# A change to a kernel

A Trainium2 kernel in raw Bass. Each change is traced through the code before it is run; then its result is given, and at the end why.

## The inputs

From the reference program:

~~~python
kernel_name = 'mk_conv_seq_d1_conv_nhwc768_a81cee'
_drawn_inputs = setup_inputs
def setup_inputs(seed: int = 0):
    np.random.seed(seed)
    _w = jnp.asarray
    def _rec_inputs():
        import jax
        import jax.numpy as jnp
        _gk = jax.random.key(seed)
        x = -4.65e-05 + 0.9999 * jax.random.normal(jax.random.fold_in(_gk, 1), (4, 128, 128, 768), jnp.float32)
        return x
    x = _rec_inputs()
    def _L0_conv_setup():
        import jax, jax.numpy as jnp
        import numpy as np
        B, H, W, C = (4, 128, 128, 768)
        NUM_BLOCKS = 8
        BLOCK = C // NUM_BLOCKS
        HSF = 1
        SCALE = 0.02
        LAMBD = 0.01
        HARD_FRAC = 1.0
        def softshrink(v, lambd):
            return jnp.where(v > lambd, v - lambd, jnp.where(v < -lambd, v + lambd, 0.0))
        key = jax.random.key(seed)
        ks = jax.random.split(key, 5)
        return {'x': jax.random.normal(ks[0], (B, H, W, C), dtype=jnp.float32), 'w1': SCALE * jax.random.normal(ks[1], (2, NUM_BLOCKS, BLOCK, BLOCK * HSF), dtype=jnp.float32), 'b1': SCALE * jax.random.normal(ks[2], (2, NUM_BLOCKS, BLOCK * HSF), dtype=jnp.float32), 'w2': SCALE * jax.random.normal(ks[3], (2, NUM_BLOCKS, BLOCK * HSF, BLOCK), dtype=jnp.float32), 'b2': SCALE * jax.random.normal(ks[4], (2, NUM_BLOCKS, BLOCK), dtype=jnp.float32)}
    _L0_conv_all = _L0_conv_setup()
    _L0_conv_in = {k: v for k, v in _L0_conv_all.items() if k in ('w1', 'b1', 'w2', 'b2', )}
    del _L0_conv_all
    return {
        "x": x,
        "L0_conv_w1": _L0_conv_in["w1"],
        "L0_conv_b1": _L0_conv_in["b1"],
        "L0_conv_w2": _L0_conv_in["w2"],
        "L0_conv_b2": _L0_conv_in["b2"],
    }
def setup_inputs(seed=0):
    import zlib
    import numpy as np
    out = dict(_drawn_inputs(seed))
    spreads = {}
    factors = {'L0_conv_b1': 8.0}
    for name, (base, spread) in spreads.items():
        noise = np.random.default_rng([zlib.crc32(name.encode()), seed]).standard_normal(out[name].shape)
        drawn = base * np.exp(spread * noise) if base else spread * noise
        out[name] = jnp.asarray(drawn.astype(out[name].dtype))
    for name, factor in factors.items():
        out[name] = (out[name] * factor).astype(out[name].dtype)
    return out
~~~

## The kernel

This version passes the check below. Parts that the changes do not touch are left out, as marked.

~~~python
from contextlib import ExitStack
import concourse.bass as bass
from concourse import mybir
ACT = mybir.ActivationFunctionType
ALU = mybir.AluOpType
F32 = mybir.dt.float32
F32R = mybir.dt.float32r
B, H, W, C = 4, 128, 128, 768
NB = 8
CB = C // NB
LAMBD = 0.01
HC = H // 2 + 1
HS = H // 2 - 1
HALF = 64
KW = W // 2 + 1
PAIRS = 2
STEPS = B * NB // PAIRS
BIG = 128
SMALL = 2 * CB - BIG
CUT = BIG - CB
CG = 4
LINE_SIZES = [CG] * 22 + [3, 2, 2, 1]
LINE_GROUPS = [(sum(LINE_SIZES[:i]), n) for i, n in enumerate(LINE_SIZES)]
NG = len(LINE_GROUPS)
assert sum(LINE_SIZES) == CB and NG % 2 == 0
RING = 5
# ... lines 27 to 42 stand in the diff
NU = len(GROUP_PAIRS)
EDGES = 1
PARTS = [(u, h) for u in range(NU) for h in range(-(-len(GROUP_PAIRS[u]) // 2))]
NP = len(PARTS)
LATE = 12
FOLD_ROWS = 10
FOLDS = -(-HALF // FOLD_ROWS)
# ... lines 50 to 55 stand in the diff
PIECES = HALF // LOAD_ROWS
STORES = 2 * len(STORE_AFTER)
COLS = {}
_at = 0
for _name, _n in (("fwd_w", W), ("fwd_w_odd", W), ("fwd_h", H), ("inv_h", H), ("inv_w_even", W), ("inv_w_odd", W),
                  ("merge_even", H), ("merge_odd", H)):
    COLS[_name] = (_at, _at + _n)
    _at += _n
TABLE = _at
FWD = 2 * W
MIX = {}
_at = 0
for _name, _n in (("w1_small_small", 2 * SMALL), ("w1_big", 2 * CB), ("w2_big", 2 * CB), ("w1_small_big", BIG),
                  ("w2_small", 2 * CB), ("b1", 2), ("b2", 2 * CB)):
    MIX[_name] = (_at, _at + _n)
    _at += _n
MIXED = _at
# ... lines 73 to 116 left out
def mixing_layout(w1, b1, w2, b2):
    import numpy as np
    w1, b1, w2, b2 = (np.asarray(a, dtype=np.float32) for a in (w1, b1, w2, b2))
    out = np.zeros((NB, 128, MIXED), np.float32)
    def part(name):
        a, b = MIX[name]
        return out[:, :, a:b]
    for name, w in (("w1_big", w1), ("w2_big", w2)):
# ... lines 125 to 127 left out
    for lo in (0, SMALL):
        rows = slice(lo, lo + SMALL)
        o = part("w1_small_big")
        o[:, rows, 0:CB], o[:, rows, CB:] = w1[1][:, CUT:], w1[0][:, CUT:, 0:CUT]
        o = part("w2_small")
        o[:, rows, 0:CB], o[:, rows, CB:] = w2[1][:, CUT:], w2[0][:, CUT:]
        part("w1_small_small")[:, rows, rows] = w1[0][:, CUT:, CUT:]
        part("b1")[:, rows, 1] = b1[1][:, CUT:]
# ... lines 136 to 138 left out
def build(nc, x, mix, table, out):
    with ExitStack() as ctx:
        def sb(name, shape, dt=F32):
# ... lines 142 to 168 stand in the diff
        cleared = sem("cleared")
        x_loaded = [[sem(f"x_loaded{p}_{i}") for i in range(PIECES)] for p in range(PAIRS)]
        stored = [sem(f"stored{p}") for p in range(PAIRS)]
# ... lines 172 to 180 left out
        line_done = sem("line_done")
        line_act = sem("line_act")
        line_dve = sem("line_dve")
# ... lines 184 to 202 left out
        shrunk = sem("shrunk")
        merge_done = sem("merge_done")
# ... lines 205 to 227 stand in the diff
        Z_BANK, BIG_BANK, SMALL_BANK, OUT_BANK = 0, 1, 3, 4
        E_BANK = OUT_BANK + 1
        ROW0_BANK = 4
        def line_bank(stage, g):
            return (g + ROW0_BANK + 1) % 8 if stage == 0 else g % 8
        def row_bank(g):
# ... lines 234 to 249 stand in the diff
            c, n = LINE_GROUPS[g]
            return ring[g % RING][:, 0:n, 0:127], xs[p][:, 1:128, c:c + n].rearrange("p h c -> p c h")
        def pack_moves(g, a=0, b=128):
            c, n = LINE_GROUPS[g]
            return ring[g % RING][:, 0:n, a:b], ydg[:, a:b, c:c + n].rearrange("p k c -> p c k")
        def spectrum(kw):
            if kw in (0, KW - 1):
                return yedge, (0 if kw == 0 else 2)
            return ydg, 2 * kw
        def evens(u):
            return [a for a, _ in GROUP_PAIRS[u]]
        def odds(u):
            return [b for _, b in GROUP_PAIRS[u] if b is not None]
# ... lines 263 to 276 left out
        def out_banks(u, h):
            bank = OUT_BANK + 2 * out_set(u, h)
            return slice(bank, bank + 2)
        def set_before(u, h):
            return max([part_at(*o) for o in PARTS[:part_at(u, h) - 1] if out_set(*o) == out_set(u, h)], default=0)
        def small_rows(u):
            return BIG if odds(u) else SMALL
        def odd_rows(g):
            return max(HG * g, 1), min(HG * g + HG, H // 2)
        def mirror(t, a, b):
            return t[:, H - a:H - b:-1, :]
        with nc.Block() as block:
            @block.sync
            def _(sp):
                sp.dma_start(tab[:, 0:FWD], table[:, 0:FWD]).then_inc(fwd_loaded, 16)
                def load_x(n, b, p):
                    src = x[bass.ds(b, 1), :, :, bass.ds(n * CB, CB)].rearrange("o h w c -> (o w) h c")
                    for i in range(PIECES):
                        a, e = i * LOAD_ROWS, (i + 1) * LOAD_ROWS
                        for lo, hi in ((a, e + (e == HALF)), (H + 1 - e, H + 1 - max(a, 1))):
                            sp.dma_start(xs[p][:, lo:hi, :], src[:, lo:hi, :]).then_inc(x_loaded[p][i], 16)
                def load_weights(n):
                    sp.dma_start(wts[:], mix[bass.ds(n, 1)].rearrange("o p c -> (o p) c")).then_inc(weights_loaded, 16)
                load_x(0, 0, 0)
                sp.dma_start(tab[:, FWD:TABLE], table[:, FWD:TABLE]).then_inc(table_loaded, 16)
                load_weights(0)
                load_x(0, 1, 1)
                def step(t, last):
                    for p in range(PAIRS):
                        q = t * PAIRS + p
                        if p == PAIRS - 1 and not last:
                            sp.wait_ge(shrunk, NP * q + NP)
                            load_weights((q + 1) // B)
                        b = q % B
                        dst = out[bass.ds(b, 1), :, :, bass.ds(q // B * CB, CB)].rearrange("o h w c -> (o w) h c")
# ... lines 312 to 318 stand in the diff
                            a = e
                        sp.wait_ge(stored[p], (t + 1) * 16 * STORES)
                        if not last:
                            load_x((q + PAIRS) // B, (q + PAIRS) % B, p)
                with sp.Fori(0, STEPS - 1) as t:
                    step(t, False)
                step(STEPS - 1, True)
            @block.tensor
# ... lines 327 to 332 stand in the diff
                    for g in range(NG):
                        bank = line_bank(0, g)
# ... lines 335 to 341 stand in the diff
                        pe.wait_ge(line_pack_sems[who], PACKED_A[who] * q + upto(packer_a, g, who))
                        for j in range(LINE_GROUPS[g][1]):
                            o = ps[:, bank, j * 128:(j + 1) * 128]
                            slot = ring[g % RING][:, j, :]
                            pe.matmul(o[0:HALF], slot[:, 0:HALF], mat("fwd_w"), start=True, stop=True)
                            mm = pe.matmul(o[HALF:127], slot[:, HALF:127], mat("fwd_w_odd"), start=True, stop=True)
                        mm.then_inc(line_done, 1)
# ... lines 349 to 355 stand in the diff
                            pe.wait_ge(tail_packed, RING * q + g + 1)
                        for j in range(LINE_GROUPS[g][1]):
# ... lines 358 to 366 stand in the diff
                    if h == 0 and u in (1, 2):
                        pe.wait_ge(zbig_ready, NP * q + part_at(u - 1, 0))
# ... lines 369 to 373 left out
                    for k, kw in enumerate([a for a, _ in pairs] + [b for _, b in pairs if b is not None]):
                        t, s = spectrum(kw)
                        mm = pe.matmul(ps[:, z_bank(u, h), k * H:(k + 1) * H],
                                       t[:, s:s + 2, :].rearrange("p k c -> p (k c)")[:, 0:BIG], mat("fwd_h"),
                                       start=True, stop=True)
                    mm.then_inc(zbig_done, 1)
                def fwd_small(q, u):
                    if u > 1:
                        pe.wait_ge(zbig_ready, NP * q + last_part(u))
                    for k, pair in enumerate(GROUP_PAIRS[u]):
                        for i, kw in enumerate(pair):
                            if kw is not None:
                                t, s = spectrum(kw)
                                mm = pe.matmul(ps[i * SMALL:(i + 1) * SMALL, z_bank(u, "small"), k * H:(k + 1) * H],
                                               t[:, s + 1, CUT:CB], mat("fwd_h"), start=True, stop=True)
                    mm.then_inc(zsmall_done, 1)
                def mix1_whole(q, u):
# ... lines 391 to 394 left out
                    n = len(evens(u)) * H
                    for i in range(halves(u)):
                        cols = slice(i * n, (i + 1) * n)
                        o = ps[:, BIG_BANK + i, 0:n]
# ... lines 399 to 404 left out
                    for i in range(halves(u)):
                        cols = slice(i * n, (i + 1) * n)
                        mm = pe.matmul(ps[:, BIG_BANK + i, 0:n], w1_parts(w1hi)[1], zlo[:, cols], start=False, stop=False)
                    mm.then_inc(split_read, 1)
                    r = small_rows(u)
                    o = ps[0:r, SMALL_BANK, 0:n]
                    hi, lo = (w1_parts(w)[0][0:r, 0:r] for w in (w1hi, w1lo))
# ... lines 412 to 415 left out
                def mix1_columns(q, u):
                    n = len(evens(u)) * H
                    for i in range(halves(u)):
                        mm = pe.matmul(ps[i * SMALL:(i + 1) * SMALL, SMALL_BANK, 0:n],
                                       mix_part("w1_big")[:, BIG:2 * CB], zbig[u % 2][:, i * n:(i + 1) * n],
                                       start=False, stop=True)
                    mm.then_inc(small_mixed, 1)
                def mix1_rows(q, u):
                    n = len(evens(u)) * H
                    hi, lo = w1_parts(w1hi)[2], w1_parts(w1lo)[2]
                    zh, zl = zsmall_hi[u % 2], zsmall_lo[u % 2]
                    for w, z, stop in ((lo, zh, False), (hi, zh, False), (hi, zl, True)):
                        for i in range(halves(u)):
                            half = slice(i * SMALL, (i + 1) * SMALL)
                            mm = pe.matmul(ps[:, BIG_BANK + i, 0:n], w[half], z[half, 0:n], start=False, stop=stop)
                    mm.then_inc(big_mixed, 1)
                def mix2_outputs(u, h):
                    for k in range(len(part_pairs(u, h))):
                        for i in range(halves(u)):
                            yield (ps[:, out_banks(u, h).start + i, k * 2 * CB:(k + 1) * 2 * CB], 2 * h + k, i, k == 0)
                def mix2_whole(q, u):
                    pe.wait_ge(hbig_ready, NU * q + u + 1)
                    n = len(evens(u))
                    for h in range(-(-n // 2)):
                        if set_before(u, h):
                            pe.wait_ge(bias_done, NP * q + set_before(u, h))
                        for o, pair, i, first in mix2_outputs(u, h):
                            k = i * n + pair
                            mm = pe.matmul(o, hbig[:, k * H:(k + 1) * H], mix_part("w2_big"),
                                           start=first, stop=False, skip_group_check=True)
                    mm.then_inc(hbig_read, 1)
                def mix2_rows(q, u):
                    pe.wait_ge(hsmall_ready, NU * q + u + 1)
                    for h in range(-(-len(evens(u)) // 2)):
                        for o, pair, i, _ in mix2_outputs(u, h):
                            half = slice(i * SMALL, (i + 1) * SMALL)
                            mm = pe.matmul(o, hsmall[half, pair * H:(pair + 1) * H], mix_part("w2_small")[half],
                                           start=False, stop=True, skip_group_check=True)
                        mm.then_inc(mix2_done, 1)
                def merge(q):
                    pe.wait_ge(shrunk, NP * q + part_at(EDGES, 0))
                    pe.wait_ge(bias_done, NP * q + part_at(NU - 3, 0))
                    o = ps[:, E_BANK, 0:2 * CB].rearrange("p (k c) -> p k c", k=2)
                    pe.matmul(o, mat("merge_even"), edge[:, :, 0:CB], start=True, stop=False)
                    pe.matmul(o, mat("merge_odd"), edge[:, :, CB:2 * CB], start=False, stop=True).then_inc(merge_done, 1)
                def keep_warm(q, n):
# ... lines 462 to 490 stand in the diff
                    for p in range(PAIRS):
# ... lines 492 to 498 stand in the diff
                            if it == 1 and p == 0:
                                pe.wait_ge(signs_set, t + 1)
# ... lines 501 to 524 left out
                        inverse_lines(q)
                        first_rows(q)
                        for g in range(1, NF):
                            rows(q, g)
            @block.scalar
            def _(act):
                def pack_lines(q, p, g):
                    if g >= RING:
                        act.wait_ge(line_done, lines_before(q, 0, g - RING) + 1)
                    act.copy(*line_pack_moves(p, g)).then_inc(line_packed_act, 1)
# ... lines 535 to 551 stand in the diff
                    act.wait_ge(row0_copied, q + 1)
                    act.dma_start(ydg[127:128, :, :], row0[:]).then_inc(row0_moved, 16)
                    act.dma_start(yedge[127:128, 0:4:2, :],
                                  row0[0:2]).then_inc(row0_moved, 16)
                def early_pack(q, g):
                    act.wait_ge(shrunk, NP * q + last_part(NU - 3))
# ... lines 558 to 563 stand in the diff
                    dst = zbig[u % 2][:, 0:m * n].rearrange("p (i n) -> p i n", i=m)[:, :, 2 * h * H:2 * h * H + k]
                    act.copy(dst, ps[:, z_bank(u, h), 0:m * k].rearrange("p (i n) -> p i n", i=m)).then_inc(zbig_ready, 1)
                def round_big(q, u):
# ... lines 567 to 569 left out
                    n = halves(u) * len(evens(u)) * H
                    act.copy(zhi[:, 0:n], zbig[u % 2][:, 0:n]).then_inc(zhi_ready, 1)
                def round_small(q, u):
# ... lines 573 to 575 left out
                    n, r = len(GROUP_PAIRS[u]) * H, small_rows(u)
                    act.copy(zsmall_hi[u % 2][0:r, 0:n],
                             ps[0:r, z_bank(u, "small"), 0:n]).then_inc(zsmall_hi_ready, 1)
                def relu(q, u):
                    n, r, m = len(evens(u)) * H, small_rows(u), halves(u)
# ... lines 581 to 584 left out
                    act.activation(hbig[:, 0:m * n].rearrange("p (i n) -> p i n", i=m),
                                   ps[:, BIG_BANK:BIG_BANK + m, 0:n], ACT.Relu, bias=b1[:, 0:1]).then_inc(hbig_ready, 1)
# ... lines 587 to 589 left out
                    act.activation(hsmall[0:r, 0:n], ps[0:r, SMALL_BANK, 0:n], ACT.Relu,
                                   bias=b1[0:r, 1:2]).then_inc(hsmall_ready, 1)
                def step(t, last):
# ... lines 593 to 599 stand in the diff
                            w = wts[CB:BIG, a:b].rearrange("p (i c) -> p i c", i=2)[:, :, 0:CB]
                            act.mul(w, w, -1.0)
                            a = MIX["w1_small_big"][0]
                            w = wts[:, a:a + 2 * BIG].rearrange("p (i c) -> p i c", i=2)[:, :, 0:CB]
# ... lines 604 to 610 stand in the diff
                                for h in range(2):
                                    if (it, h) in PARTS:
# ... lines 613 to 621 left out
                        act.copy(ydg[:, 0:2, :].rearrange("p k c -> p (k c)"),
                                 ps[:, E_BANK, 0:2 * CB]).then_inc(merged, 1)
                        for g in range(2, RING):
# ... lines 625 to 631 stand in the diff
                            for g in range(RING):
                                pack_lines(q + 1, 1 - p, g)
                act.wait_ge(cleared, 1)
# ... lines 635 to 640 stand in the diff
            @block.vector
            def _(dve):
                def fold(q, p, i):
                    a, b = fold_rows(i)
                    xp, xm = xs[p][:, a:b, :], mirror(xs[p], a, b)
                    if i == FOLDS - 1:
                        edges = xs[p][:, 0:HALF + 1:HALF, :]
                        dve.tensor_tensor(edges, edges, edges, ALU.add)
                    dve.tensor_tensor(xp, xp, xm, ALU.add).then_inc(pair_sums, 1)
                    dve.wait_ge(pair_sums, FOLDS * q + i + 1)
                    dve.scalar_tensor_tensor(xm, xm, -2.0, xp, ALU.mult, ALU.add).then_inc(pairs_folded, 1)
                def pack_lines(q, p, g):
                    dve.wait_ge(line_done, lines_before(q, 0, g - RING) + 1)
                    dve.tensor_copy(*line_pack_moves(p, g)).then_inc(line_packed_dve, 1)
# ... lines 655 to 682 stand in the diff
                    n = halves(u) * len(evens(u)) * H
                    dve.tensor_tensor(zlo[:, 0:n], zbig[u % 2][:, 0:n], zhi[:, 0:n], ALU.subtract).then_inc(zlo_ready, 1)
                    n, r = len(GROUP_PAIRS[u]) * H, small_rows(u)
                    dve.wait_ge(zsmall_hi_ready, NU * q + u + 1)
                    dve.tensor_tensor(zsmall_lo[u % 2][0:r, 0:n], ps[0:r, z_bank(u, "small"), 0:n],
                                      zsmall_hi[u % 2][0:r, 0:n], ALU.subtract).then_inc(zsmall_ready, 1)
                def shrink(q, u, h):
                    pairs, m = part_pairs(u, h), halves(u)
                    ne, at = len(pairs), part_at(u, h)
                    n = m * ne * 2 * CB
                    v, c = biased[at % 2][:, 0:n], clamped[:, 0:n]
                    def parts(t):
                        return t.rearrange("p (i k c) -> p i k c", i=m, c=2 * CB)
                    d = ps[:, out_banks(u, h), 0:ne * 2 * CB][:, 0:m].rearrange("p i (k c) -> p i k c", c=2 * CB)
                    b2 = mix_part("b2").rearrange("p (i k c) -> p i k c", i=1, k=1).broadcast_to([128, m, ne, 2 * CB])
                    dve.wait_ge(mix2_done, NP * q + at)
# ... lines 699 to 705 stand in the diff
                    dve.wait_ge(clamp_done, NP * q + at)
                    first = 0
                    if (u, h) == (EDGES, 0):
                        dve.tensor_tensor(edge[:], parts(v)[:, :, 0, :], parts(c)[:, :, 0, :], ALU.subtract)
                        first = 1
                    lo = 2 * pairs[first][0]
                    dst = ydg[:, lo:lo + 2 * m * (ne - first), :].rearrange("p (k i r) c -> p i k (r c)", i=m, r=2)
                    dve.tensor_tensor(dst, parts(v)[:, :, first:ne, :], parts(c)[:, :, first:ne, :],
                                      ALU.subtract).then_inc(shrunk, 1)
                def add_halves(q, p, g):
                    a, b = odd_rows(g)
                    xm = mirror(xs[p], a, b)
                    u, v = (ps[:, row_bank(g) + i, 0:HG * CB].rearrange("p (h c) -> p h c", c=CB) for i in (0, 1))
# ... lines 719 to 738 stand in the diff
                        dve.wait_ge(x_loaded[p][piece], times * 32)
                def fold_in(q, t, p, it):
                    for i in FOLD_IN[it]:
# ... lines 742 to 748 stand in the diff
                    remainder(q, 0)
                    remainder(q, 1)
                def step(t, last):
                    for p in range(PAIRS):
                        q = t * PAIRS + p
                        fold_next = not (last and p == PAIRS - 1)
# ... lines 755 to 763 left out
                                fold_in(q, t, p, it)
                        dve.wait_ge(merged, q + 1)
# ... lines 766 to 802 stand in the diff
    import numpy as np
    import concourse.bacc as bacc
# ... lines 805 to 809 left out
    args = [nc.dram_tensor(f"in_{name}", a.shape, mybir.dt.from_np(a.dtype), kind="ExternalInput").ap()
            for name, a in arrays.items()]
    out = nc.dram_tensor("out", (B, H, W, C), F32, kind="ExternalOutput").ap()
# ... lines 813 to 815 left out
~~~

## The check

Each version is built for the chip and then run in the instruction-level simulator with its race detector on. The run must end, and the outputs must be finite and agree with the reference within bounds. A version can fail by a data race, a semaphore race, a deadlock, NaN or inf, wrong values, a read of memory that it has not written, or a refusal by the build. The simulator fills memory that was never written with NaN and refuses most reads of bytes that still belong to an earlier tile. The race detector takes semaphore waits and drains, with what follows from them, as order. Queue order serves between TensorE's matmuls and transposes, except in the row-tile case below; on another engine it does not order a compute instruction's write after an earlier compute instruction's read, whatever the distance. It also counts as data races, when nothing orders them, two engines on one PSUM bank and 32-partition quadrant, reads included; two matmuls from different row tiles of one tiling mode into one bank and quadrant; and two Pool instructions in which different Q7 cores both read or both write the same 16 partitions, the cores being counted from each operand's start partition. A wait on an engine's compute instruction covers its earlier compute instructions. Most reads of SBUF or PSUM bytes last written under another tensor's name are refused, padding included.

## Change 1, to the kernel above

~~~diff
--- before.py
+++ after.py
@@ -27,16 +27,19 @@
 def packer_a(g):
     return "act" if g < RING + 2 or g % 3 == 2 else "dve"
 def packer_h(g):
-    return "act" if g < RING or g % 3 == 2 else "dve"
-def mover(stage, g):
-    if stage == 0 and g < 4:
+    if g < RING or g in (10, 16, 22):
         return "act"
-    return "dve" if g % 2 else "act"
+    return "dve" if g % 2 else "pool"
+def mover(g):
+    return "dve" if g >= 4 and g % 2 else "act"
 def upto(owner, g, who):
     return sum(owner(i) == who for i in range(g + 1))
 PACKED_A = {who: upto(packer_a, NG - 1, who) for who in ("act", "dve")}
-PACKED_H = {who: upto(packer_h, NG - 1, who) for who in ("act", "dve")}
-MOVED = {who: [upto(lambda g, s=s: mover(s, g), NG - 1, who) for s in (0, 1)] for who in ("act", "dve")}
+PACKED_H = {who: upto(packer_h, NG - 1, who) for who in ("act", "dve", "pool")}
+MOVED = {who: upto(mover, NG - 1, who) for who in ("act", "dve")}
+UNITS = [(g, g + 1) for g in range(0, 22, 2)] + [(g,) for g in range(22, NG)]
+NUNITS = len(UNITS)
+UNIT_OF = {g: i for i, unit in enumerate(UNITS) for g in unit}
 GROUP_PAIRS = ([[(6, 7), (8, 9), (10, 11), (12, 13)], [(0, 64), (14, 15), (16, 17), (18, 19)]]
                + [[(k + i, k + i + 1) for i in range(0, 8, 2)] for k in range(20, 60, 8)]
                + [[(60, 61), (62, 63)], [(2, 3), (4, 5)], [(1, None)]])
@@ -50,6 +53,10 @@
 FOLD_IN = {1: (0, 1, 2), 2: (3,), 3: (4,), 4: (5,), 5: (6,)}
 HG = 5
 NF = HC // HG
+PLAIN = 4
+HEAD = HG * PLAIN
+TAIL = H - HEAD
+POOL_MINUS = (5, 7, 9, 11)
 FIRST_LINES = 22
 STORE_AFTER = (1, 3, 5, 7, 9, 11, 12)
 LOAD_ROWS = 16
@@ -142,27 +149,42 @@
             return ctx.enter_context(nc.sbuf_tensor(name, shape, dt))
         def sem(name):
             return ctx.enter_context(nc.semaphore(name))
+        def base():
+            return -(-nc.sbuf_base // 32) * 32
+        def over(name, shape, dt, at, words):
+            return nc.alloc_sbuf_tensor_at(name, shape, dt, offset=at + 4 * words)
+        area = base()
+        sb("area", [128, TAIL * CB])
+        ylo = over("ylo", [128, TAIL, CB], F32R, area, 0)
+        ucopy = over("ucopy", [128, TAIL, CB], F32, area, 0)
+        zbig = [over(f"zbig{j}", [128, 8 * H], F32, area, 8 * H * j) for j in range(2)]
+        zhi = over("zhi", [128, 8 * H], F32R, area, 16 * H)
+        zlo = over("zlo", [128, 8 * H], F32R, area, 24 * H)
+        zsmall_hi = [over(f"zsmall_hi{j}", [128, 4 * H], F32R, area, (32 + 4 * j) * H) for j in range(2)]
+        zsmall_lo = [over(f"zsmall_lo{j}", [128, 4 * H], F32R, area, (40 + 4 * j) * H) for j in range(2)]
+        hbig = over("hbig", [128, 8 * H], F32, area, 48 * H)
+        hsmall = over("hsmall", [128, 4 * H], F32, area, 56 * H)
+        biased = [over(f"biased{j}", [128, 8 * CB], F32, area, 60 * H + 8 * CB * j) for j in range(2)]
+        clamped = over("clamped", [128, 8 * CB], F32, area, 60 * H + 16 * CB)
+        edge = over("edge", [128, 2, 2 * CB], F32, area, 60 * H + 24 * CB)
+        assert 60 * H + 28 * CB == TAIL * CB
+        tab_at = base()
         tab = sb("tab", [128, TABLE])
+        odd_lo = over("odd_lo", [128, W], F32R, tab_at, COLS["inv_w_odd"][0])
+        odd_hi = sb("odd_hi", [128, W], F32R)
+        even_hi = sb("even_hi", [128, W], F32R)
+        even_lo = sb("even_lo", [128, W], F32R)
         xs = [sb(f"x{p}", [W, H, CB]) for p in range(PAIRS)]
+        y_at = base()
         ydg = sb("ydg", [128, 128, CB])
+        yhi = over("yhi", [128, 128, CB], F32R, y_at, 0)
         yedge = sb("yedge", [128, 4, CB])
         row0 = sb("row0", [128, CB])
+        ring = [sb(f"ring{j}", [128, CG, 128]) for j in range(RING)]
+        w1hi = sb("w1hi", [128, 3 * BIG], F32R)
+        wts_at = base()
         wts = sb("wts", [128, MIXED])
-        zbig = [sb(f"zbig{j}", [128, 8 * H]) for j in range(2)]
-        zhi = sb("zhi", [128, 8 * H], F32R)
-        zlo = sb("zlo", [128, 8 * H], F32R)
-        zsmall_hi = [sb(f"zsmall_hi{j}", [128, 4 * H], F32R) for j in range(2)]
-        zsmall_lo = [sb(f"zsmall_lo{j}", [128, 4 * H], F32R) for j in range(2)]
-        w1hi = sb("w1hi", [128, 3 * BIG], F32R)
-        w1lo = sb("w1lo", [128, 3 * BIG], F32R)
-        hbig = sb("hbig", [128, 8 * H])
-        hsmall = sb("hsmall", [128, 4 * H])
-        shrink_or_v = sb("shrink_or_v", [128, 3 * 4 * 2 * CB])
-        biased = [shrink_or_v[:, j * 8 * CB:(j + 1) * 8 * CB] for j in range(2)]
-        clamped = shrink_or_v[:, 16 * CB:24 * CB]
-        ucopy = [shrink_or_v[:, j * HG * CB:(j + 1) * HG * CB].rearrange("p (h c) -> p h c", c=CB) for j in range(4)]
-        edge = sb("edge", [128, 2, 2 * CB])
-        ring = [sb(f"ring{j}", [128, CG, 128]) for j in range(RING)]
+        w1lo = over("w1lo", [128, MIXED], F32R, wts_at, 0)
         ps = ctx.enter_context(nc.psum_tensor("ps", [128, 8, 512], F32))
         fwd_loaded = sem("fwd_loaded")
         table_loaded = sem("table_loaded")
@@ -205,23 +227,31 @@
         merged = sem("merged")
         packed_act = sem("packed_act")
         packed_dve = sem("packed_dve")
+        packed_pool = sem("packed_pool")
         tail_packed = sem("tail_packed")
         u_done = sem("u_done")
         v_done = sem("v_done")
         uv_ready = sem("uv_ready")
-        plus_ready = sem("plus_ready")
-        y_ready = sem("y_ready")
+        y_plus = sem("y_plus")
+        batch_ready = [sem(f"batch_ready{i}") for i in range(len(STORE_AFTER))]
+        inv_hi_ready = sem("inv_hi_ready")
+        inv_lo_ready = sem("inv_lo_ready")
+        head_moved = sem("head_moved")
+        hi_moved = sem("hi_moved")
+        lo_moved = sem("lo_moved")
         line_pack_sems = {"act": line_packed_act, "dve": line_packed_dve}
-        pack_sems = {"act": packed_act, "dve": packed_dve}
+        pack_sems = {"act": packed_act, "dve": packed_dve, "pool": packed_pool}
         line_sems = {"act": line_act, "dve": line_dve}
         def mat(name):
             a, b = COLS[name]
             return tab[:, a:b]
         def w1_parts(t):
+            if t is w1lo:
+                return tuple(t[:, a:a + BIG] for a in (MIX[n][0] for n in ("w1_small_small", "w1_big", "w1_small_big")))
             return t[:, 0:BIG], t[:, BIG:2 * BIG], t[:, 2 * BIG:3 * BIG]
         def w1_sources():
             a, b = MIX["w1_small_small"][0], MIX["w1_small_big"][0]
-            return (wts[:, a:a + 2 * BIG], slice(0, 2 * BIG)), (wts[:, b:b + BIG], slice(2 * BIG, 3 * BIG))
+            return ((slice(a, a + 2 * BIG), slice(0, 2 * BIG)), (slice(b, b + BIG), slice(2 * BIG, 3 * BIG)))
         def mix_part(name):
             a, b = MIX[name]
             return wts[:, a:b]
@@ -234,16 +264,33 @@
             return 2 * ((g + 1) % 4)
         def lines_before(q, stage, g):
             return 2 * NG * q + stage * NG + g
-        def moved_count(q, stage, g, who):
-            return sum(MOVED[who]) * q + (MOVED[who][0] if stage else 0) + upto(lambda i: mover(stage, i), g, who)
-        def wait_moved(engine, q, stage, g):
-            who = mover(stage, g)
-            engine.wait_ge(line_sems[who], moved_count(q, stage, g, who))
-        def line_moves(stage, g):
+        def moved_count(q, g, who):
+            return MOVED[who] * q + upto(mover, g, who)
+        def wait_moved(engine, q, g):
+            who = mover(g)
+            engine.wait_ge(line_sems[who], moved_count(q, g, who))
+        def batch_of(g):
+            return next(i for i, last in enumerate(STORE_AFTER) if g <= last)
+        def batch_part(g):
+            return 2 if g == NF - 1 else 1
+        def wait_batch(engine, q, g):
+            engine.wait_ge(batch_ready[batch_of(g)], 2 * q + 4)
+        def wait_unit(engine, q, g):
+            engine.wait_ge(head_moved, NUNITS * q + UNIT_OF[g] + 1)
+            engine.wait_ge(lo_moved, NUNITS * q + UNIT_OF[g] + 1)
+        def line_moves(g):
             c, n = LINE_GROUPS[g]
-            rows = 127 if stage == 0 else 128
-            return (ydg[0:rows, :, c:c + n],
-                    ps[0:rows, line_bank(stage, g), 0:n * 128].rearrange("p (c k) -> p k c", c=n))
+            return (ydg[0:127, :, c:c + n],
+                    ps[0:127, line_bank(0, g), 0:n * 128].rearrange("p (c k) -> p k c", c=n))
+        def unit_parts(i):
+            unit = UNITS[i]
+            c, n = LINE_GROUPS[unit[0]]
+            bank, n = line_bank(1, unit[0]), n * len(unit)
+            d = ps[:, bank:bank + len(unit), 0:n * 128 // len(unit)].rearrange("p b (c k) -> p k (b c)", k=128)
+            return slice(c, c + n), d[:, 0:HEAD], d[:, HEAD:H]
+        def ucopy_of(g):
+            a, b = odd_rows(g)
+            return ydg[:, a:b, :] if g < PLAIN else ucopy[:, a - HEAD:b - HEAD, :]
         def fold_rows(i):
             return max(FOLD_ROWS * i, 1), min(FOLD_ROWS * i + FOLD_ROWS, HALF)
         def line_pack_moves(p, g):
@@ -312,7 +359,7 @@
                         a = 0
                         for g in STORE_AFTER:
                             e = HG * (g + 1)
-                            sp.wait_ge(y_ready, NF * q + NF + g + 1)
+                            wait_batch(sp, q, g)
                             sp.dma_start(dst[:, a:e, :], xs[p][:, a:e, :]).then_inc(stored[p], 16)
                             lo, hi = H - min(e, H // 2) + 1, H - max(a, 1) + 1
                             sp.dma_start(dst[:, lo:hi, :], xs[p][:, lo:hi, :]).then_inc(stored[p], 16)
@@ -327,6 +374,7 @@
             def _(pe):
                 def forward_lines(q, p):
                     pe.wait_ge(uv_ready, NF * q + NF - 3)
+                    pe.wait_ge(y_plus, NF * q + PLAIN)
                     pe.wait_ge(pairs_folded, FOLDS * (q + 1))
                     pe.matmul(ps[:, ROW0_BANK, 0:CB], mat("fwd_w"), xs[p][:, 0, :],
                               start=True, stop=True).then_inc(row0_done, 1)
@@ -335,7 +383,7 @@
                         if g == 7:
                             pe.wait_ge(row0_copied, q + 1)
                         elif g > 7:
-                            wait_moved(pe, q, 0, g - 8)
+                            wait_moved(pe, q, g - 8)
                         elif g % 2:
                             pe.wait_ge(uv_ready, NF * q + NF - 3 + (g + 1) // 2)
                         who = packer_a(g)
@@ -349,7 +397,7 @@
                 def inverse_lines(q):
                     for g in range(NG):
                         if g >= 8:
-                            wait_moved(pe, q, 1, g - 8)
+                            wait_unit(pe, q, g - 8)
                         who = packer_h(g)
                         pe.wait_ge(pack_sems[who], PACKED_H[who] * q + upto(packer_h, g, who))
                         if g < RING:
@@ -358,9 +406,9 @@
                             mm = pe.matmul(ps[:, line_bank(1, g), j * 128:(j + 1) * 128], ring[g % RING][:, j, :],
                                            mat("inv_h"), start=True, stop=True)
                         mm.then_inc(line_done, 1)
-                def lines_moved(q, stage, g=NG - 1):
+                def lines_moved(q):
                     for who in ("act", "dve"):
-                        pe.wait_ge(line_sems[who], moved_count(q, stage, g, who))
+                        pe.wait_ge(line_sems[who], moved_count(q, NG - 1, who))
                 def fwd_big(q, u, h):
                     if u == EDGES and h == 0:
                         pe.wait_ge(edges_copied, q + 1)
@@ -462,29 +510,35 @@
                     pe.wait_ge(zsmall_ready, NU * q + NU)
                     for i in range(n):
                         pe.matmul(ps[:, Z_BANK, 0:H], mat("inv_h"), mat("fwd_h"), start=True, stop=True)
+                def split_rows(o, hi, lo, a, b, cols):
+                    yh, yl = yhi[:, a:b, cols], ylo[:, a - HEAD:b - HEAD, cols]
+                    pe.matmul(o, lo, yh, start=True, stop=False)
+                    pe.matmul(o, hi, yh, start=False, stop=False)
+                    return pe.matmul(o, hi, yl, start=False, stop=True)
+                def odd_part(q, g, cols):
+                    a, b = odd_rows(g)
+                    o = ps[:, row_bank(g) + 1, 0:(b - a) * CB].rearrange("p (h c) -> p h c", c=CB)[:, :, cols]
+                    return split_rows(o, odd_hi[:], odd_lo[:], HC + a - 1, HC + b - 1, cols)
+                def even_part(q, g, cols):
+                    o = ps[:, row_bank(g), 0:HG * CB].rearrange("p (h c) -> p h c", c=CB)[:, :, cols]
+                    a, b = HG * g, HG * g + HG
+                    if g < PLAIN:
+                        return pe.matmul(o, mat("inv_w_even"), ydg[:, a:b, cols], start=True, stop=True)
+                    return split_rows(o, even_hi[:], even_lo[:], a, b, cols)
                 def rows(q, g):
-                    bank = row_bank(g)
                     if g >= 4:
                         pe.wait_ge(uv_ready, NF * q + NF + g - 3)
-                    a, b = odd_rows(g)
-                    pe.matmul(ps[:, bank + 1, 0:(b - a) * CB], mat("inv_w_odd"),
-                              ydg[:, HC + a - 1:HC + b - 1, :].rearrange("p h c -> p (h c)"),
-                              start=True, stop=True).then_inc(v_done, 1)
-                    pe.matmul(ps[:, bank, 0:HG * CB], mat("inv_w_even"),
-                              ydg[:, HG * g:HG * g + HG, :].rearrange("p h c -> p (h c)"),
-                              start=True, stop=True).then_inc(u_done, 1)
+                    odd_part(q, g, slice(0, CB)).then_inc(v_done, 1)
+                    even_part(q, g, slice(0, CB)).then_inc(u_done, 1)
                 def first_rows(q):
-                    a, b = odd_rows(0)
                     c = LINE_GROUPS[FIRST_LINES][0]
-                    v, u = (ps[:, row_bank(0) + i, 0:n * CB].rearrange("p (h c) -> p h c", c=CB)
-                            for i, n in ((1, b - a), (0, HG)))
-                    yv, yu = ydg[:, HC + a - 1:HC + b - 1, :], ydg[:, 0:HG, :]
-                    lines_moved(q, 1, FIRST_LINES - 1)
-                    pe.matmul(v[:, :, 0:c], mat("inv_w_odd"), yv[:, :, 0:c], start=True, stop=True)
-                    pe.matmul(u[:, :, 0:c], mat("inv_w_even"), yu[:, :, 0:c], start=True, stop=True)
-                    lines_moved(q, 1)
-                    pe.matmul(v[:, :, c:CB], mat("inv_w_odd"), yv[:, :, c:CB], start=True, stop=True).then_inc(v_done, 1)
-                    pe.matmul(u[:, :, c:CB], mat("inv_w_even"), yu[:, :, c:CB], start=True, stop=True).then_inc(u_done, 1)
+                    wait_unit(pe, q, FIRST_LINES - 1)
+                    pe.wait_ge(inv_lo_ready, 1)
+                    odd_part(q, 0, slice(0, c))
+                    even_part(q, 0, slice(0, c))
+                    wait_unit(pe, q, NG - 1)
+                    odd_part(q, 0, slice(c, CB)).then_inc(v_done, 1)
+                    even_part(q, 0, slice(c, CB)).then_inc(u_done, 1)
                 pe.wait_ge(fwd_loaded, 16)
                 pe.wait_ge(cleared, 1)
                 with pe.Fori(0, STEPS) as t:
@@ -492,7 +546,7 @@
                         q = t * PAIRS + p
                         forward_lines(q, p)
                         pe.wait_ge(table_loaded, 16)
-                        lines_moved(q, 0)
+                        lines_moved(q)
                         pe.wait_ge(row0_moved, 32 * (q + 1))
                         for it in range(NU):
                             fwd_big(q, it, 0)
@@ -535,17 +589,24 @@
                 def pack(q, g):
                     act.wait_ge(line_done, lines_before(q, 1, g - RING) + 1)
                     act.copy(*pack_moves(g)).then_inc(packed_act, 1)
-                def lines(q, p, stage):
+                def lines(q, p):
                     for g in range(NG):
-                        if mover(stage, g) == "act":
-                            act.wait_ge(line_done, lines_before(q, stage, g) + 1)
-                            act.copy(*line_moves(stage, g)).then_inc(line_act, 1)
-                        n = g + (RING if stage else RING)
-                        if n < NG and (packer_h if stage else packer_a)(n) == "act":
-                            if stage:
-                                pack(q, n)
-                            else:
-                                pack_lines(q, p, n)
+                        if mover(g) == "act":
+                            act.wait_ge(line_done, lines_before(q, 0, g) + 1)
+                            act.copy(*line_moves(g)).then_inc(line_act, 1)
+                        n = g + RING
+                        if n < NG and packer_a(n) == "act":
+                            pack_lines(q, p, n)
+                def inverse_lines(q):
+                    for g in range(NG):
+                        n = g + RING
+                        if n < NG and packer_h(n) == "act":
+                            pack(q, n)
+                        if g == UNITS[UNIT_OF[g]][-1]:
+                            cols, head, tail = unit_parts(UNIT_OF[g])
+                            act.wait_ge(line_done, lines_before(q, 1, g) + 1)
+                            act.copy(yhi[:, HEAD:H, cols], tail).then_inc(hi_moved, 1)
+                            act.copy(ydg[:, 0:HEAD, cols], head).then_inc(head_moved, 1)
                 def move_row0(q):
                     act.wait_ge(row0_done, q + 1)
                     act.copy(row0[:], ps[:, ROW0_BANK, 0:CB]).then_inc(row0_copied, 1)
@@ -558,6 +619,9 @@
                     act.copy(*pack_moves(g, LATE, 128)).then_inc(packed_act, 1)
                 def copy_big(q, u, h):
                     act.wait_ge(zbig_done, NP * q + part_at(u, h))
+                    if u == 0 and h == 0:
+                        act.wait_ge(y_plus, NF * q + NF)
+                        wait_batch(act, q - 1, POOL_MINUS[-1])
                     if u >= 2:
                         act.wait_ge(big_mixed, NU * q + u - 1)
                     k, n, m = len(part_pairs(u, h)) * H, len(evens(u)) * H, halves(u)
@@ -593,7 +657,7 @@
                     for p in range(PAIRS):
                         q = t * PAIRS + p
                         move_row0(q)
-                        lines(q, p, 0)
+                        lines(q, p)
                         if p == 0:
                             act.wait_ge(weights_loaded, (t + 1) * 16)
                             a, b = MIX["w1_big"][0], MIX["w2_big"][1]
@@ -604,7 +668,7 @@
                             act.mul(w, w, -1.0).then_inc(signs_set, 1)
                             act.wait_ge(signs_set, t + 1)
                             for w, to in w1_sources():
-                                mm = act.copy(w1hi[:, to], w)
+                                mm = act.copy(w1hi[:, to], wts[:, w])
                             mm.then_inc(w1hi_ready, 1)
                         for it in range(NU + 1):
                             if it < NU:
@@ -625,7 +689,7 @@
                             early_pack(q, g)
                         act.wait_ge(merged, q + 1)
                         act.wait_ge(shrunk, NP * q + NP)
-                        lines(q, p, 1)
+                        inverse_lines(q)
                         if not (last and p == PAIRS - 1):
                             act.wait_ge(pairs_folded, FOLDS * (q + 2))
                             act.wait_ge(line_done, lines_before(q + 1, 0, 0))
@@ -635,6 +699,9 @@
                 act.wait_ge(pairs_folded, FOLDS)
                 for g in range(RING):
                     pack_lines(0, 0, g)
+                act.wait_ge(table_loaded, 16)
+                act.copy(odd_hi[:], mat("inv_w_odd"))
+                act.copy(even_hi[:], mat("inv_w_even")).then_inc(inv_hi_ready, 1)
                 with act.Fori(0, STEPS - 1) as t:
                     step(t, False)
                 step(STEPS - 1, True)
@@ -655,28 +722,33 @@
                 def pack(q, g):
                     dve.wait_ge(line_done, lines_before(q, 1, g - RING) + 1)
                     dve.tensor_copy(*pack_moves(g)).then_inc(packed_dve, 1)
-                def lines(q, p, stage):
+                def lines(q, p):
                     for g in range(NG):
-                        if mover(stage, g) == "dve":
-                            dve.wait_ge(line_done, lines_before(q, stage, g) + 1)
-                            dve.tensor_copy(*line_moves(stage, g)).then_inc(line_dve, 1)
-                        if stage == 0:
-                            n = g + RING
-                            if n < NG and packer_a(n) == "dve":
-                                pack_lines(q, p, n)
-                        else:
-                            n = g + RING
-                            if n < NG and packer_h(n) == "dve":
-                                pack(q, n)
+                        if mover(g) == "dve":
+                            dve.wait_ge(line_done, lines_before(q, 0, g) + 1)
+                            dve.tensor_copy(*line_moves(g)).then_inc(line_dve, 1)
+                        n = g + RING
+                        if n < NG and packer_a(n) == "dve":
+                            pack_lines(q, p, n)
+                def inverse_lines(q):
+                    for g in range(NG):
+                        n = g + RING
+                        if n < NG and packer_h(n) == "dve":
+                            pack(q, n)
+                        if g == UNITS[UNIT_OF[g]][-1]:
+                            cols, _, tail = unit_parts(UNIT_OF[g])
+                            dve.wait_ge(hi_moved, NUNITS * q + UNIT_OF[g] + 1)
+                            dve.tensor_tensor(ylo[:, :, cols], tail, yhi[:, HEAD:H, cols],
+                                              ALU.subtract).then_inc(lo_moved, 1)
                 def copy_edges(q):
                     for who in ("act", "dve"):
-                        dve.wait_ge(line_sems[who], moved_count(q, 0, NG - 1, who))
+                        dve.wait_ge(line_sems[who], moved_count(q, NG - 1, who))
                     dve.tensor_copy(yedge[0:HALF, 0:4:2, :], ydg[0:HALF, 0:2, :])
                     dve.tensor_copy(yedge[HALF:127, 1:4:2, :], ydg[HALF:127, 0:2, :]).then_inc(edges_copied, 1)
                 def split_weights(t):
                     dve.wait_ge(w1hi_ready, t + 1)
                     for w, to in w1_sources():
-                        mm = dve.tensor_tensor(w1lo[:, to], w, w1hi[:, to], ALU.subtract)
+                        mm = dve.tensor_tensor(w1lo[:, w], wts[:, w], w1hi[:, to], ALU.subtract)
                     mm.then_inc(w1lo_ready, 1)
                 def remainder(q, u):
                     dve.wait_ge(zhi_ready, NU * q + u + 1)
@@ -699,7 +771,7 @@
                     if at > 1:
                         dve.wait_ge(shrunk, NP * q + at - 1)
                     else:
-                        dve.wait_ge(y_ready, NF * q + NF)
+                        dve.wait_ge(y_plus, NF * q + NF)
                     dve.tensor_tensor(parts(v), d, b2, ALU.add).then_inc(bias_done, 1)
                     dve.wait_ge(bias_done, NP * q + at)
                     dve.tensor_scalar(c, v, LAMBD, -LAMBD, ALU.min, ALU.max).then_inc(clamp_done, 1)
@@ -719,20 +791,18 @@
                     dve.wait_ge(v_done, NF * q + g + 1)
                     dve.scalar_tensor_tensor(xm, xm, 0.5, v[:, 0:b - a, :], ALU.mult, ALU.add)
                     dve.wait_ge(u_done, NF * q + g + 1)
-                    if g >= 4:
-                        dve.wait_ge(y_ready, NF * q + NF + g - 3)
                     lo = a - HG * g
                     for h in (0, HALF):
                         if HG * g <= h < HG * g + HG:
                             dve.scalar_tensor_tensor(xs[p][:, h, :], xs[p][:, h, :], 0.5, u[:, h - HG * g, :],
                                                      ALU.mult, ALU.add)
-                    dve.scalar_tensor_tensor(ucopy[g % 4][:, 0:b - a, :], xs[p][:, a:b, :], 0.5, u[:, lo:lo + b - a, :],
+                    dve.scalar_tensor_tensor(ucopy_of(g), xs[p][:, a:b, :], 0.5, u[:, lo:lo + b - a, :],
                                              ALU.mult, ALU.add).then_inc(uv_ready, 1)
                 def subtract(q, p, g):
                     a, b = odd_rows(g)
                     xm = mirror(xs[p], a, b)
-                    dve.wait_ge(plus_ready, NF * q + g + 1)
-                    dve.tensor_tensor(xm, ucopy[g % 4][:, 0:b - a, :], xm, ALU.subtract).then_inc(y_ready, 1)
+                    dve.wait_ge(y_plus, NF * q + NF + g + 1)
+                    dve.tensor_tensor(xm, ucopy_of(g), xm, ALU.subtract).then_inc(batch_ready[batch_of(g)], batch_part(g))
                 def wait_loaded(p, times, i):
                     a, b = fold_rows(i)
                     for piece in range(a // LOAD_ROWS, (b - 1) // LOAD_ROWS + 1):
@@ -742,7 +812,7 @@
                         wait_loaded(1 - p, t + 1 + p, i)
                         fold(q + 1, 1 - p, i)
                 def to_mixing(q, t, p):
-                    lines(q, p, 0)
+                    lines(q, p)
                     copy_edges(q)
                     if p == 0:
                         split_weights(t)
@@ -766,37 +836,59 @@
                         dve.wait_ge(shrunk, NP * q + NP)
                         for g in range(RING):
                             dve.tensor_copy(*pack_moves(g, 0, LATE)).then_inc(tail_packed, 1)
-                        lines(q, p, 1)
+                        inverse_lines(q)
                         for g in range(NF + 2):
                             if g < NF:
                                 add_halves(q, p, g)
-                            if g >= 2:
+                            if g >= 2 and g - 2 not in POOL_MINUS:
                                 subtract(q, p, g - 2)
                         if fold_next:
                             to_mixing(q + 1, t + p, 1 - p)
                 dve.memset(yedge[:], 0.0).then_inc(cleared, 1)
                 dve.memset(clamped[0:1, 0:1], 0.0).then_inc(uv_ready, NF)
-                dve.memset(clamped[0:1, 1:2], 0.0).then_inc(y_ready, NF)
+                dve.memset(clamped[0:1, 1:2], 0.0).then_inc(y_plus, NF)
+                for i, ready in enumerate(batch_ready):
+                    dve.memset(clamped[0:1, 2 + i:3 + i], 0.0).then_inc(ready, 2)
                 dve.wait_ge(uv_ready, NF)
-                dve.wait_ge(y_ready, NF)
+                dve.wait_ge(y_plus, NF)
+                for ready in batch_ready:
+                    dve.wait_ge(ready, 2)
                 dve.wait_ge(cleared, 1)
                 for i in range(FOLDS):
                     wait_loaded(0, 1, i)
                     fold(0, 0, i)
                 to_mixing(0, 0, 0)
+                dve.wait_ge(inv_hi_ready, 1)
+                dve.tensor_tensor(odd_lo[:], mat("inv_w_odd"), odd_hi[:], ALU.subtract)
+                dve.tensor_tensor(even_lo[:], mat("inv_w_even"), even_hi[:], ALU.subtract).then_inc(inv_lo_ready, 1)
                 with dve.Fori(0, STEPS - 1) as t:
                     step(t, False)
                 step(STEPS - 1, True)
             @block.gpsimd
             def _(pool):
+                def pack(q, g):
+                    pool.wait_ge(line_done, lines_before(q, 1, g - RING) + 1)
+                    pool.wait_ge(cleared, 1)
+                    pool.tensor_copy(*pack_moves(g)).then_inc(packed_pool, 1)
+                def add(q, p, g):
+                    a, b = odd_rows(g)
+                    pool.wait_ge(uv_ready, NF * q + NF + g + 1)
+                    pool.tensor_tensor(xs[p][:, a:b, :], ucopy_of(g), mirror(xs[p], a, b), ALU.add).then_inc(y_plus, 1)
+                def subtract(q, p, g):
+                    a, b = odd_rows(g)
+                    xm = mirror(xs[p], a, b)
+                    pool.wait_ge(y_plus, NF * q + NF + g + 1)
+                    pool.tensor_tensor(xm, ucopy_of(g), xm, ALU.subtract).then_inc(batch_ready[batch_of(g)], 1)
                 def step(t):
                     for p in range(PAIRS):
                         q = t * PAIRS + p
+                        for g in range(RING, NG):
+                            if packer_h(g) == "pool":
+                                pack(q, g)
                         for g in range(NF):
-                            a, b = odd_rows(g)
-                            pool.wait_ge(uv_ready, NF * q + NF + g + 1)
-                            pool.tensor_tensor(xs[p][:, a:b, :], ucopy[g % 4][:, 0:b - a, :], mirror(xs[p], a, b),
-                                               ALU.add).then_inc(plus_ready, 1)
+                            add(q, p, g)
+                            if g in POOL_MINUS:
+                                subtract(q, p, g)
                 with pool.Fori(0, STEPS) as t:
                     step(t)
 def kernel(x, L0_conv_w1, L0_conv_b1, L0_conv_w2, L0_conv_b2):
~~~

### Trace

1. The diff, hunk by hunk.
   - Packers and movers: inverse packs now go to act, dve and pool; `mover` covers the forward stage only; inverse lines move in `UNITS`, 11 pairs plus 4 singles, NUNITS = 15.
   - Constants: PLAIN 4, HEAD 20, TAIL 108, `POOL_MINUS` 5, 7, 9, 11.
   - Allocation: `area` holds `ylo`, `ucopy` and the mixing buffers; `yhi` lies over `ydg`, `w1lo` over `wts`, `odd_lo` over `tab`.
   - Semaphores: `y_plus`, seven `batch_ready`, `head_moved`, `hi_moved`, `lo_moved`, `inv_hi_ready`, `inv_lo_ready`, `packed_pool`.
   - sync: stores wait on `batch_ready`.
   - PE: `forward_lines` waits on `y_plus`; `inverse_lines` waits on units; row matmuls are split into hi/lo.
   - act: `inverse_lines` copies tail to `yhi`, then head to `ydg`; new waits in `copy_big`; the inverse tables are copied once.
   - dve: `ylo` subtraction, in-place `w1lo`, `ucopy_of`, new seeds.
   - pool: packs, adds and some subtractions.

2. Space, since the total is near the limit. In bytes: area 41472, tab 4096, three F32R tables 1536, xs 98304, ydg 49152, yedge 1536, row0 384, rings 10240, w1hi 1536, wts 1026*4 = 4104. The sum is 212360. The Trainium skill's SBUF page gives 224 KiB less 16 KiB of descriptor scratch, which is about 208 KiB. The old list also sums to 212360. It fits.

3. Aliases of `area`. 60*128 + 28*96 = 7680 + 2688 = 10368 = 108*96, as the assert demands. Can dve's `ylo` write hit bytes still being read by dve's last shrink? Queue order would not cover that, but `dve.wait_ge(shrunk, NP * q + NP)` precedes `inverse_lines`. PE's reads of hbig, zlo and edge precede the `line_done` behind `hi_moved`, and act's reads precede `hi_moved` itself. Closed.

4. `ylo` against `ucopy`. For g = 4, dve writes ucopy rows 0:5, the bytes of ylo rows 0:5, which are y rows 20:25. `even_part` for g = 4 reads exactly those, and dve has waited on `u_done`. For g = 12, `even_part` reads 60:65 while ucopy writes 60:64. Odd parts read from row 65 (g = 0) to 127 (g = 12), beyond all ucopy rows. For g < 4, ucopy goes into `ydg[:, a:b]`, rows 1 to 19, again after `u_done`. Names match: plain even parts read ydg rows 0:20 written as `ydg`, and split parts read `yhi` rows from 20 written as `yhi`. Closed.

5. Re-entry into the next forward stage. Forward moves overwrite ydg after PE has waited for `y_plus` at NF*q + 4 (the previous pair's adds 0 to 3) and `uv_ready` at NF*q + 10. The latter is `add_halves` 9, and a wait on it covers dve's earlier subtractions 0 to 6. `copy_big` for u = 0 waits for all adds and for batch {10, 11}, behind which pool's subtractions 5, 7, 9 and 11 lie. On the dve side subtraction 12 is the last reader of ucopy. Can act's `zbig` write overtake that subtraction? zbig0 covers words 0 to 1023, which are ucopy rows 0 to 10, y rows 20 to 30, in groups 4 to 6; those are complete. Later buffers follow dve's own signals. Closed for zbig0.

6. Batch counts. Batches are {0,1}, {2,3}, {4,5}, {6,7}, {8,9}, {10,11}, {12}; each gets 2 per pair, the last by `batch_part(12)` = 2. Seed 2, so the wait at q = 0 is 4 and at q = 31 is 66. Could dve's increment for group 4 of q+1 precede pool's for group 5 of q? The `copy_big` wait on batch {10, 11} orders them. Closed.

7. Pool packs are 6, 8, 12, 14, 18, 20, 24. For g = 6 the wait is on `line_done` of inverse group 1, which PE issues after `tail_packed`, itself after `merged` and `shrunk`. The slot g % 5 is free by the same wait. Pool touches only SBUF. Its operands span the same partitions, so the same cores serve them.

8. `w1lo` over `wts`. The slices cover w1_small_small, the first 128 columns of w1_big, and w1_small_big. `mix1_columns` reads w1_big columns 128:192, still under `wts`. `odd_lo` replaces exactly inv_w_odd, and its later readers use `odd_lo` after `inv_lo_ready`. No stale name.

9. Inverse unit moves, PSUM side. `unit_parts(0)` gives groups 0 and 1, banks 0 and 1, columns 0:8; head is k 0:20 and tail is k 20:128 of each 128-word line. Both views lie in the same two banks on all 128 partitions. The merged (b c) dimension has stride 128 throughout, as 4*128 = 512, so the view is legal. On act:
   `act.copy(yhi[:, HEAD:H, cols], tail).then_inc(hi_moved, 1)`
   `act.copy(ydg[:, 0:HEAD, cols], head).then_inc(head_moved, 1)`
   On dve:
   `dve.wait_ge(hi_moved, NUNITS * q + UNIT_OF[g] + 1)`
   `dve.tensor_tensor(ylo[:, :, cols], tail, yhi[:, HEAD:H, cols], ALU.subtract)`
   Is act's head copy ordered against dve's tail read? For q = 0, unit 0, dve is released at `hi_moved` = 1, the end of the tail copy. Act's next instruction is the head copy, with no wait. Its signal `head_moved` is waited on only by PE in `wait_unit`, and dve never waits on it. Act does not wait on `lo_moved` before the head copy. So both engines read banks 0 and 1, every quadrant, with nothing between them.

10. The same for a middle unit: unit 5 holds groups 10 and 11, banks 2 and 3, released at 15q + 6; again head copy and tail subtraction are both free. Last: unit 14, group 25, bank 1, released at 15q + 15, same pattern. The Trainium skill's PSUM page says ScalarE and VectorE on one bank and quadrant collide, reads against reads included and even at disjoint columns, and the check counts it. The pattern repeats on every unit of every pair, and the release point makes the overlap the natural schedule.

11. PE side of the units: group 8 waits `wait_unit(q, 0)`, which needs both `head_moved` and `lo_moved`, so refilling banks is safe. `first_rows` uses banks 2 and 3 after unit 10, which is past groups 18 and 19. No cycle appears among act, dve, pool and PE: act depends on `line_done`, dve on act, PE on both for units eight groups back.

12. Weighing: the aliases, counts, space and names close. The unordered PSUM reads of step 9 do not, and they are present on every schedule from the first inverse unit of the first pair. Values would come out right if that overlap were ignored, so the expected first failure is a report of a PSUM bank conflict between the scalar and vector engines.

Verdict before the run: it fails with a data race (chance of passing: 4 in 100).

### Result

The version failed with a data race.

~~~text
PsumBankConflict: PSUM bank conflict (core 0): DVE READ(ps) and the earlier Activation READ(ps) both use PSUM bank 0, partitions 0-31, and nothing orders them: the earlier instruction is Activation instruction #102 and engine DVE is only synchronized with Activation instructions through #101.
Prior Instruction I-3332 : ACT TensorCopy out=[dt.float32@ydg_set:[[12288, 128], [96, 20], [1, 8]]] in=[dt.float32@ps_set:[[4096, 128], [1, 20], [128, 8]]]  update:S[head_moved]++1
Current Instruction I-4829 : DVE TensorTensor wait:S[hi_moved]>=R[DVE_tmp_4826] out=[dt.float32r@ylo_49_set:[[10368, 128], [96, 108], [1, 8]]] in=[dt.float32@ps_set+20:[[4096, 128], [1, 108], [128, 8]], dt.float32r@yhi_66_set+1920:[[12288, 128], [96, 108], [1, 8]]] op=AluOpType.subtract  update:S[lo_moved]++1
~~~

## Trying a fix

Step 9 found this fault: Activation instruction #102, unit 0's head copy, increments `head_moved`, while the DVE subtraction waits only for `hi_moved`, which covers through #101. A repair can put the head copy before what DVE awaits; swapping act's two copies does this.

~~~diff
--- before.py
+++ after.py
@@ -606,6 +606,6 @@
                             cols, head, tail = unit_parts(UNIT_OF[g])
                             act.wait_ge(line_done, lines_before(q, 1, g) + 1)
+                            act.copy(ydg[:, 0:HEAD, cols], head).then_inc(head_moved, 1)
                             act.copy(yhi[:, HEAD:H, cols], tail).then_inc(hi_moved, 1)
-                            act.copy(ydg[:, 0:HEAD, cols], head).then_inc(head_moved, 1)
                 def move_row0(q):
                     act.wait_ge(row0_done, q + 1)
~~~

With the tail copy last, the wait on `hi_moved` covers both PSUM reads of the unit. Act's next unit lies in other banks, and PE refills only after `head_moved` and `lo_moved`. Counts, waits and space stay as they were, and the two copies write disjoint rows, so no cycle arises. The remaining risk is a second fault in the aliases, the batch semaphores or left-out lines, which the early stop hid. Chance of passing: 80 in 100.

The patched version passed the check.

The run confirms that the swap removes the conflict and that the check finds nothing behind it; the patched version was not run on a chip. The patch cures the fault: the wait on `hi_moved` now covers both of Activation's reads. It gives up the overlap of a unit's head copy with DVE's subtraction on the same unit. A DVE wait on `head_moved` would be another place to mend; it was not run.

## Why change 1 failed

The deciding rule stands in the check and in the Trainium skill's PSUM page: two engines on one bank and quadrant collide, reads against reads included, and disjoint columns do not help. That page measured ScalarE-read with VectorE-read as an error, with wrong data for the readers, so a chip would be harmed too when the reads overlap. Before the change, `mover` gave each inverse group's bank to one engine, which alone evacuated it.

The trace in hindsight. The verdict before the run was right, and step 9 decided it. Step 5 is false in "dve's earlier subtractions 0 to 6": 5 is in `POOL_MINUS` and is Pool's, so DVE does 0 to 4 and 6 there. Its conclusion stands, as only groups below 4 keep their copy in `ydg`. The other numbers recount: 212360 bytes both old and new against about 208 KiB, `batch_ready` waits of 4 and 66, releases at 15q + 6 and 15q + 15. The patched version passes with the aliases, the batch counts and the space unchanged, which settles those doubts for the check only, not for a chip.

To carry over. When two engines access one PSUM bank and quadrant, as in an evacuation split between ScalarE and VectorE, check that what the second engine waits for covers every access of the first that does not itself wait for the second, even where the columns differ and both only read.
